# A change to a kernel

A Trainium2 kernel in Tile. Each change is traced through the code before it is run; then its result is given, and at the end why.

## The inputs

From the reference program:

~~~python
kernel_name = 'mk_xattn_ffn_d2_seqx_r4_153a5c'
~~~

The reference program's inputs, by name, type and shape:

~~~text
x: float32 [2, 1024, 256]
ctx_768: float32 [2, 77, 192]
L0_xattn_w_q: float32 [256, 256]
L0_xattn_b_q: float32 [256]
L0_xattn_w_k: float32 [192, 256]
L0_xattn_b_k: float32 [256]
L0_xattn_w_v: float32 [192, 256]
L0_xattn_b_v: float32 [256]
L0_xattn_w_o: float32 [256, 256]
L0_xattn_b_o: float32 [256]
L0_ffn_router_w: float32 [8, 256]
L0_ffn_router_b: float32 [8]
L0_ffn_w1: float32 [8, 256, 1024]
L0_ffn_b1: float32 [8, 1024]
L0_ffn_w2: float32 [8, 1024, 256]
L0_ffn_b2: float32 [8, 256]
L0_ffn_gamma: float32 [256]
L0_ffn_beta: float32 [256]
L1_xattn_ln1_g: float32 [256]
L1_xattn_ln1_b: float32 [256]
L1_xattn_ln2_g: float32 [192]
L1_xattn_ln2_b: float32 [192]
L1_xattn_Wq: float32 [256, 256]
L1_xattn_bq: float32 [256]
L1_xattn_Wk: float32 [192, 256]
L1_xattn_bk: float32 [256]
L1_xattn_Wv: float32 [192, 256]
L1_xattn_bv: float32 [256]
L1_xattn_Wo: float32 [256, 256]
L1_xattn_bo: float32 [256]
L1_ffn_tile_sigs: float32 [8, 32]
L1_ffn_W: float32 [8, 256, 256]
L1_ffn_b: float32 [8, 256]
~~~

## The kernel

This version passes the check below.

~~~python
import math
from contextlib import ExitStack
import concourse.bass as bass
import concourse.tile as tile
from concourse import mybir
from concourse._compat import with_exitstack
from concourse.masks import make_identity
F32 = mybir.dt.float32
AF = mybir.ActivationFunctionType
ALU = mybir.AluOpType
AX = mybir.AxisListType
PSUM = bass.MemoryType.PSUM
P = 128
B, S, D = 2, 1024, 256
L, DC = 77, 192
H, HD = 16, 16
F = 1024
NT, NP = 8, 32
CH = 512
NI = CH // P
NC = B * S // CH
KC = D // P
CK = DC // 2
EPS = 1e-5
C_BQ, C_BK, C_B1, C_G1, C_BE1, C_BQ1, C_BK1, C_BV1, C_G2, C_BE2, C_MASK, C_RANK, N_COL = (
    0, 2, 4, 12, 14, 16, 18, 20, 22, 24, 26, 30, 38,
)
R_BO, R_B2, R_GAMMA, R_BETA, R_BO1, R_BV, N_ROW = range(7)
@with_exitstack
def tile_blocks(ctx: ExitStack, tc: tile.TileContext, a: dict, out: bass.AP):
    nc = tc.nc
    const = ctx.enter_context(tc.tile_pool(name="const", bufs=1))
    work = ctx.enter_context(tc.tile_pool(name="work", bufs=2))
    ps1 = ctx.enter_context(tc.tile_pool(name="ps1", bufs=4, space=PSUM))
    ps2 = ctx.enter_context(tc.tile_pool(name="ps2", bufs=2, space=PSUM))
    def bank(name):
        return ps1.tile([P, 512], F32, tag="bank", name=name)
    def load(name, shape, src, eng=nc.sync):
        t = const.tile(shape, F32, tag=name, name=name)
        eng.dma_start(t, src)
        return t
    def rows_of(w):
        return w.rearrange("(k p) n -> p k n", p=P)
    cx = load("cx", [L, B, DC], a["ctx"].rearrange("b l d -> l b d"))
    x_in = a["x"].rearrange("b s d -> (b s) d").rearrange("(c i p) d -> c p i d", p=P, i=NI)
    xs = [load("x_0", [P, NI, D], x_in[0], nc.scalar)]
    cols = load("cols", [P, N_COL], a["cols"])
    wk = load("wk", [CK, 2, D], a["wk"].rearrange("(k p) n -> p k n", p=CK))
    wv = load("wv", [CK, 2, D], a["wv"].rearrange("(k p) n -> p k n", p=CK))
    rows = load("rows", [P, N_ROW, D], a["rows"].partition_broadcast(P), nc.gpsimd)
    wq = load("wq", [P, KC, D], rows_of(a["wq"]), nc.scalar)
    wo = load("wo", [P, KC, D], rows_of(a["wo"]))
    xs.append(load("x_1", [P, NI, D], x_in[1]))
    w1 = load("w1", [P, KC, F], rows_of(a["w1"][0]))
    w2 = load("w2", [P, F // P, D], rows_of(a["w2"][0]))
    xs += [load(f"x_{c}", [P, NI, D], x_in[c]) for c in range(2, NC)]
    wk1 = load("wk1", [CK, 2, D], a["wk1"].rearrange("(k p) n -> p k n", p=CK))
    wv1 = load("wv1", [CK, 2, D], a["wv1"].rearrange("(k p) n -> p k n", p=CK))
    wqT = load("wqT", [P, KC, D], rows_of(a["wqT"]))
    wo1 = load("wo1", [P, KC, D], rows_of(a["wo1"]))
    sigT = load("sigT", [NP, NT], a["sigT"])
    peT = load("peT", [NP, S], a["peT"])
    bT = load("bT", [NT, D], a["b"])
    wT = load("wT", [P, KC, NT, D], a["wT"].rearrange("(k p) t n -> p k t n", p=P))
    def col(i, p=P):
        return cols[:p, i : i + 1]
    ident = const.tile([P, P], F32, tag="ident", name="ident")
    make_identity(nc, ident)
    mhalf = const.tile([P, NI], F32, tag="mhalf", name="mhalf")
    nc.gpsimd.memset(mhalf, -0.5)
    ones = const.tile([1, P], F32, tag="ones", name="ones")
    nc.gpsimd.memset(ones, 1.0)
    def normed(x, n, d, name, p=P, twice=False):
        st = work.tile([P, NI, nc.vector.BN_STATS_DIM], F32, tag="st", name=f"st_{name}")
        mv = work.tile([P, NI, nc.vector.BN_AGGR_DIM], F32, tag="mv", name=f"mv_{name}")
        rs = work.tile([P, NI], F32, tag="rs", name=f"rs_{name}")
        for i in range(n):
            nc.vector.bn_stats(st[:p, i, :], x[:p, i, :])
            nc.vector.bn_aggr(mv[:p, i, :], st[:p, i, :])
        nc.vector.tensor_scalar(
            rs[:p, :n], mv[:p, :n, 1],
            1.0 + EPS if twice else 1.0, EPS * EPS if twice else EPS, ALU.mult, ALU.add,
        )
        nc.gpsimd.tensor_tensor(rs[:p, :n], rs[:p, :n], mhalf[:p, :n], ALU.pow)
        y = work.tile([P, NI, D], F32, tag="xn", name=f"n_{name}", bufs=3)
        for i in range(n):
            nc.vector.tensor_scalar(
                y[:p, i, :d], x[:p, i, :], mv[:p, i, 0:1], rs[:p, i : i + 1],
                ALU.subtract, ALU.mult,
            )
        return y
    def transposed(x, name):
        y = work.tile([P, KC, CH], F32, tag="xT", name=f"xT_{name}")
        for k in range(KC):
            ps = bank(f"ps_xT_{name}_{k}")
            for i in range(NI):
                nc.tensor.transpose(
                    ps[:, i * P : (i + 1) * P], x[:, i, k * P : (k + 1) * P], ident
                )
            nc.scalar.copy(y[:, k, :], ps)
        return y
    def context_T(x, name, g=None, b=None):
        y = const.tile([CK, 2, B * L], F32, tag=name, name=name)
        ps = bank(f"ps_{name}").rearrange("p (k n) -> p k n", k=2)
        for k in range(2):
            for e in range(B):
                nc.tensor.transpose(
                    ps[:CK, k, e * L : (e + 1) * L],
                    x[:L, e, k * CK : (k + 1) * CK],
                    ident[:L, :L],
                )
        for k in range(2):
            if g is None:
                nc.vector.tensor_copy(y[:, k, :], ps[:CK, k, : B * L])
            else:
                nc.vector.tensor_scalar(
                    y[:, k, :], ps[:CK, k, : B * L], col(g + k, CK), col(b + k, CK),
                    ALU.mult, ALU.add,
                )
        return y
    def projected_T(w, xT, name):
        ps = bank(f"ps_{name}").rearrange("p (g n) -> p g n", g=2)
        for g in range(KC):
            for k in range(2):
                nc.tensor.matmul(
                    ps[:, g, : B * L], w[:, k, g * P : (g + 1) * P], xT[:, k, :],
                    start=k == 0, stop=k == 1,
                )
        return ps
    cxT = context_T(cx, "cxT")
    ps = projected_T(wk, cxT, "k")
    kbd = const.tile([P, B, KC, 4, L], F32, tag="kbd", name="kbd")
    for g in range(KC):
        for h in range(4):
            nc.vector.tensor_scalar(
                kbd[:, :, g, h, :],
                ps[:, g, : B * L].rearrange("p (b l) -> p b l", b=B),
                col(C_BK + g), col(C_MASK + h), ALU.add, ALU.mult,
            )
    vz = const.tile([L, B, H // 2, 2, 2, HD], F32, tag="vz", name="vz")
    nc.gpsimd.memset(vz, 0.0)
    for e in range(B):
        ps = bank(f"ps_v_{e}")
        for k in range(2):
            nc.tensor.matmul(
                ps[:L, :D], cxT[:, k, e * L : (e + 1) * L], wv[:, k, :],
                start=k == 0, stop=k == 1,
            )
        for h in range(2):
            nc.vector.tensor_tensor(
                vz[:, e, :, h, h, :],
                ps[:L, :D].rearrange("p (m h d) -> p m h d", h=2, d=HD)[:, :, h, :],
                rows[:L, R_BV, :].rearrange("p (m h d) -> p m h d", h=2, d=HD)[:, :, h, :],
                ALU.add,
            )
    def second_context():
        n2 = normed(cx, B, DC, "cx", p=L)
        x2T = context_T(n2, "x2T", C_G2, C_BE2)
        kT = const.tile([P, KC, B * L], F32, tag="kT", name="kT")
        vT = const.tile([P, KC, B * L], F32, tag="vT", name="vT")
        for y, w, bias in ((kT, wk1, C_BK1), (vT, wv1, C_BV1)):
            ps = projected_T(w, x2T, f"c{bias}")
            for g in range(KC):
                nc.vector.tensor_scalar(
                    y[:, g, :], ps[:, g, : B * L], col(bias + g), None, ALU.add
                )
        wqk = const.tile([P, KC, B * L], F32, tag="wqk", name="wqk")
        wqkg = const.tile([P, KC, B * L], F32, tag="wqkg", name="wqkg")
        ps = bank("ps_wqk").rearrange("p (g n) -> p g n", g=2)
        for g in range(KC):
            for k in range(KC):
                nc.tensor.matmul(
                    ps[:, g, : B * L], wqT[:, k, g * P : (g + 1) * P], kT[:, k, :],
                    start=k == 0, stop=k == KC - 1,
                )
        for g in range(KC):
            nc.vector.tensor_copy(wqk[:, g, :], ps[:, g, : B * L])
            nc.vector.tensor_scalar(
                wqkg[:, g, :], ps[:, g, : B * L], col(C_G1 + g), None, ALU.mult
            )
        ps = bank("ps_row")
        for k in range(KC):
            nc.tensor.matmul(ps[:1, : B * L], col(C_BQ1 + k), kT[:, k, :], start=k == 0, stop=False)
        for k in range(KC):
            nc.tensor.matmul(
                ps[:1, : B * L], col(C_BE1 + k), wqk[:, k, :], start=False, stop=k == KC - 1
            )
        row = const.tile([1, B * L], F32, tag="row", name="row")
        nc.vector.tensor_copy(row, ps[:1, : B * L])
        vo = const.tile([L, B, D], F32, tag="vo", name="vo")
        ps = bank("ps_vo").rearrange("p (b n) -> p b n", b=B)
        for e in range(B):
            for k in range(KC):
                nc.tensor.matmul(
                    ps[:L, e, :], vT[:, k, e * L : (e + 1) * L], wo1[:, k, :],
                    start=k == 0, stop=k == KC - 1,
                )
        nc.vector.tensor_copy(vo, ps[:L])
        return wqkg, row, vo
    def choices():
        neg = const.tile([NP, NT], F32, tag="neg", name="neg")
        sign = const.tile([NP, NT], F32, tag="sign", name="sign")
        nc.vector.tensor_scalar(neg, sigT, 0.0, None, ALU.is_lt)
        nc.vector.scalar_tensor_tensor(sign, sigT, 0.0, neg, ALU.is_gt, ALU.subtract)
        ns = S // P
        ps = bank("ps_choice")[:, : ns * NT].rearrange("p (s t) -> p s t", t=NT)
        for s in range(ns):
            nc.tensor.matmul(ps[:, s, :], peT[:, s * P : (s + 1) * P], sign, start=True, stop=True)
        top = const.tile([P, ns], F32, tag="top", name="top")
        first = const.tile([P, ns], F32, tag="first", name="first")
        hit = const.tile([P, ns, NT], F32, tag="hit", name="hit")
        oh = const.tile([P, ns, NT], F32, tag="oh", name="oh")
        nc.vector.tensor_reduce(top, ps, AX.X, ALU.max)
        nc.vector.tensor_tensor(
            hit, ps, top.unsqueeze(2).to_broadcast([P, ns, NT]), ALU.is_equal
        )
        rank = cols[:, C_RANK : C_RANK + NT].unsqueeze(1).to_broadcast([P, ns, NT])
        nc.vector.tensor_tensor(hit, hit, rank, ALU.mult)
        nc.vector.tensor_reduce(first, hit, AX.X, ALU.max)
        nc.vector.tensor_tensor(
            oh, hit, first.unsqueeze(2).to_broadcast([P, ns, NT]), ALU.is_equal
        )
        ohT = const.tile([NT, S], F32, tag="ohT", name="ohT")
        for half in range(2):
            ps = bank(f"ps_ohT_{half}")
            for i in range(4):
                nc.tensor.transpose(ps[:NT, i * P : (i + 1) * P], oh[:, half * 4 + i, :], ident)
            nc.vector.tensor_copy(ohT[:, half * 512 : (half + 1) * 512], ps[:NT, :])
        bias = const.tile([P, ns, D], F32, tag="bias", name="bias")
        for m in range(ns // 2):
            ps = bank(f"ps_bias_{m}").rearrange("p (s n) -> p s n", s=2)
            for i in range(2):
                s = 2 * m + i
                nc.tensor.matmul(
                    ps[:, i, :], ohT[:, s * P : (s + 1) * P], bT, start=True, stop=True
                )
            nc.scalar.copy(bias[:, 2 * m : 2 * m + 2, :], ps)
        return oh, bias
    def with_row(y, x, r, op=ALU.add):
        nc.gpsimd.tensor_tensor(y, x, rows[:, r, :].unsqueeze(1).to_broadcast([P, NI, D]), op)
    def attention0(c, x):
        e = c * CH // S
        xT = transposed(normed(x, NI, D, f"a{c}"), f"a{c}")
        with_row(x, x, R_BO)
        qT = work.tile([P, KC, CH], F32, tag="qT", name=f"qT_{c}")
        for g in range(KC):
            ps = bank(f"ps_q_{c}_{g}")
            for k in range(KC):
                nc.tensor.matmul(
                    ps, wq[:, k, g * P : (g + 1) * P], xT[:, k, :],
                    start=k == 0, stop=k == KC - 1,
                )
            nc.scalar.activation(qT[:, g, :], ps, AF.Identity, bias=col(C_BQ + g))
        for i in range(NI):
            tok = slice(i * P, (i + 1) * P)
            pT = work.tile([L, H, P], F32, tag="pT", name=f"pT_{c}_{i}")
            for g in range(KC):
                n = f"{c}_{i}_{g}"
                sc = ps2.tile([P, 2, 512], F32, tag="sc", name=f"sc_{n}")
                for j in range(2):
                    half = slice(j * 64, j * 64 + 64)
                    nc.tensor.matmul(
                        sc[:, j, : 4 * L],
                        qT[half, g, tok],
                        kbd[half, e, g].rearrange("p h l -> p (h l)"),
                        start=True, stop=True,
                    )
                scv = sc[:, :, : 4 * L].rearrange("p j (h l) -> p j h l", l=L)
                mx = work.tile([P, 2, 4], F32, tag="mx", name=f"mx_{n}")
                nc.vector.tensor_reduce(mx, scv, AX.X, ALU.max)
                pr = work.tile([P, 2, 4, L], F32, tag="pr", name=f"pr_{n}", bufs=3)
                nc.vector.tensor_tensor(
                    pr, scv, mx.unsqueeze(3).to_broadcast([P, 2, 4, L]), ALU.subtract
                )
                nc.scalar.activation(pr, pr, AF.Exp, scale=1.0 / math.sqrt(HD))
                sm = work.tile([P, 2, 4], F32, tag="sm", name=f"sm_{n}")
                nc.vector.tensor_reduce(sm, pr, AX.X, ALU.add)
                nc.vector.reciprocal(sm, sm)
                nc.gpsimd.tensor_tensor(
                    pr, pr, sm.unsqueeze(3).to_broadcast([P, 2, 4, L]), ALU.mult
                )
                for j in range(2):
                    ps = bank(f"ps_pT_{n}_{j}")
                    for h in range(4):
                        nc.tensor.transpose(ps[:L, h * P : (h + 1) * P], pr[:, j, h, :], ident)
                    h0 = g * 8 + j * 4
                    nc.scalar.copy(
                        pT[:, h0 : h0 + 4, :], ps[:L].rearrange("p (h t) -> p h t", h=4)
                    )
            ps = bank(f"ps_o_{c}_{i}")
            for g in range(KC):
                for m in range(4):
                    for h in range(2):
                        nc.tensor.matmul(
                            ps[32 * m : 32 * m + 32, g * P : (g + 1) * P],
                            vz[:, e, g * 4 + m, h].rearrange("p a d -> p (a d)"),
                            pT[:, g * 8 + m * 2 + h, :],
                            start=h == 0, stop=h == 1,
                        )
            oT = work.tile([P, KC, P], F32, tag="oT", name=f"oT_{c}_{i}")
            nc.scalar.copy(oT, ps[:, : KC * P].rearrange("p (g t) -> p g t", g=KC))
            ps = bank(f"ps_y_{c}_{i}")
            for g in range(KC):
                nc.tensor.matmul(
                    ps[:, :D], oT[:, g, :], wo[:, g, :], start=g == 0, stop=g == KC - 1
                )
            nc.vector.tensor_tensor(x[:, i, :], ps[:, :D], x[:, i, :], ALU.add)
    def ffn0(c, x):
        t = normed(x, NI, D, f"f{c}")
        tT = transposed(t, f"f{c}")
        tb = work.tile([P, NI, D], F32, tag="tb", name=f"tb_{c}")
        with_row(tb, t, R_B2)
        with_row(x, x, R_BETA)
        hT = []
        for f in range(F // P):
            ps = bank(f"ps_h_{c}_{f}")
            for k in range(KC):
                nc.tensor.matmul(
                    ps, w1[:, k, f * P : (f + 1) * P], tT[:, k, :],
                    start=k == 0, stop=k == KC - 1,
                )
            hT.append(work.tile([P, CH], F32, tag="hT", name=f"hT_{c}_{f}", bufs=12))
            nc.scalar.activation(hT[f], ps, AF.Relu, bias=col(C_B1 + f))
        for i in range(NI):
            ps = bank(f"ps_eo_{c}_{i}")
            for f in range(F // P):
                nc.tensor.matmul(
                    ps[:, :D], hT[f][:, i * P : (i + 1) * P], w2[:, f, :],
                    start=f == 0, stop=f == F // P - 1,
                )
            nc.vector.tensor_tensor(tb[:, i, :], ps[:, :D], tb[:, i, :], ALU.add)
        z = normed(tb, NI, D, f"g{c}")
        with_row(z, z, R_GAMMA, ALU.mult)
        nc.gpsimd.tensor_tensor(x, x, z, ALU.add)
    def attention1(c, x, wqkg, row, vo):
        e = c * CH // S
        keys = slice(e * L, (e + 1) * L)
        xT = transposed(normed(x, NI, D, f"b{c}", twice=True), f"b{c}")
        with_row(x, x, R_BO1)
        ps = bank(f"ps_s1_{c}")
        for i in range(NI):
            to = ps[:, i * L : (i + 1) * L]
            for k in range(KC):
                nc.tensor.matmul(
                    to, xT[:, k, i * P : (i + 1) * P], wqkg[:, k, keys], start=k == 0, stop=False
                )
            nc.tensor.matmul(to, ones, row[:, keys], start=False, stop=True)
        scv = ps[:, : NI * L].rearrange("p (i l) -> p i l", l=L)
        mx = work.tile([P, NI], F32, tag="mx1", name=f"mx1_{c}")
        nc.vector.tensor_reduce(mx, scv, AX.X, ALU.max)
        pr = work.tile([P, NI, L], F32, tag="pr1", name=f"pr1_{c}")
        nc.vector.tensor_tensor(pr, scv, mx.unsqueeze(2).to_broadcast([P, NI, L]), ALU.subtract)
        nc.scalar.activation(pr, pr, AF.Exp, scale=1.0 / math.sqrt(D))
        sm = work.tile([P, NI], F32, tag="sm1", name=f"sm1_{c}")
        nc.vector.tensor_reduce(sm, pr, AX.X, ALU.add)
        nc.vector.reciprocal(sm, sm)
        ps = bank(f"ps_pT1_{c}")
        for i in range(NI):
            nc.tensor.transpose(ps[:L, i * P : (i + 1) * P], pr[:, i, :], ident)
        pT = work.tile([L, CH], F32, tag="pT1", name=f"pT1_{c}")
        nc.scalar.copy(pT, ps[:L])
        for i in range(NI):
            ps = bank(f"ps_y1_{c}_{i}")
            nc.tensor.matmul(
                ps[:, :D], pT[:, i * P : (i + 1) * P], vo[:, e, :], start=True, stop=True
            )
            nc.vector.scalar_tensor_tensor(
                x[:, i, :], ps[:, :D], sm[:, i : i + 1], x[:, i, :], ALU.mult, ALU.add
            )
    def ffn1(c, x, oh, bias):
        s0 = c * NI % (S // P)
        xT = transposed(normed(x, NI, D, f"h{c}"), f"h{c}")
        nc.gpsimd.tensor_tensor(x, x, bias[:, s0 : s0 + NI, :], ALU.add)
        for i in range(NI):
            for m in range(NT // 2):
                ps = bank(f"ps_t_{c}_{i}_{m}")
                for k in range(KC):
                    nc.tensor.matmul(
                        ps,
                        xT[:, k, i * P : (i + 1) * P],
                        wT[:, k, 2 * m : 2 * m + 2, :].rearrange("p t n -> p (t n)"),
                        start=k == 0, stop=k == KC - 1,
                    )
                for u in range(2):
                    nc.vector.scalar_tensor_tensor(
                        x[:, i, :], ps[:, u * D : (u + 1) * D],
                        oh[:, s0 + i, 2 * m + u : 2 * m + u + 1], x[:, i, :],
                        ALU.mult, ALU.add,
                    )
            r0 = c * CH + i * P
            nc.sync.dma_start(out[r0 : r0 + P, :], x[:, i, :])
    second = chosen = None
    for step in range(NC + 3):
        a0, f0, a1, f1 = (c if 0 <= (c := step - n) < NC else None for n in range(4))
        if a0 is not None:
            attention0(a0, xs[a0])
        if f0 is not None:
            ffn0(f0, xs[f0])
        if step == 1:
            second = second_context()
            chosen = choices()
        if a1 is not None:
            attention1(a1, xs[a1], *second)
        if f1 is not None:
            ffn1(f1, xs[f1], *chosen)
def _positions():
    import numpy as np
    pos = np.arange(S, dtype=np.float32)[:, None]
    div = np.exp(np.arange(0, NP, 2, dtype=np.float32) * np.float32(-math.log(10000.0) / NP))
    ang = (pos * div).astype(np.float32)
    pe = np.zeros((S, NP), np.float32)
    pe[:, 0::2] = np.sin(ang)
    pe[:, 1::2] = np.cos(ang)
    rank = np.tile(np.arange(NT, 0, -1, dtype=np.float32), (P, 1))
    mask = (np.arange(P)[:, None] % 64 // HD == np.arange(4)).astype(np.float32)
    return np.ascontiguousarray(pe.T), mask, rank
def _layout(i):
    import numpy as np
    def per_partition(v, p=P):
        v = np.asarray(v).reshape(-1, p).T
        return np.pad(v, ((0, P - p), (0, 0)))
    peT, mask, rank = _positions()
    cols = np.concatenate(
        [per_partition(i[n]) for n in ("L0_xattn_b_q", "L0_xattn_b_k")]
        + [per_partition(np.asarray(i["L0_ffn_b1"])[0])]
        + [
            per_partition(i["L1_xattn_" + n])
            for n in ("ln1_g", "ln1_b", "bq", "bk", "bv")
        ]
        + [per_partition(i["L1_xattn_" + n], CK) for n in ("ln2_g", "ln2_b")]
        + [mask, rank],
        axis=1,
    )
    rows = np.stack(
        [
            np.asarray(i["L0_xattn_b_o"]),
            np.asarray(i["L0_ffn_b2"])[0],
            np.asarray(i["L0_ffn_gamma"]),
            np.asarray(i["L0_ffn_beta"]),
            np.asarray(i["L1_xattn_bo"]),
            np.asarray(i["L0_xattn_b_v"]),
        ]
    )
    return {
        "x": i["x"],
        "ctx": i["ctx_768"],
        "cols": cols,
        "rows": rows,
        "wq": i["L0_xattn_w_q"],
        "wk": i["L0_xattn_w_k"],
        "wv": i["L0_xattn_w_v"],
        "wo": i["L0_xattn_w_o"],
        "w1": i["L0_ffn_w1"],
        "w2": i["L0_ffn_w2"],
        "wqT": np.asarray(i["L1_xattn_Wq"]).T,
        "wk1": i["L1_xattn_Wk"],
        "wv1": i["L1_xattn_Wv"],
        "wo1": i["L1_xattn_Wo"],
        "sigT": np.asarray(i["L1_ffn_tile_sigs"]).T,
        "wT": np.asarray(i["L1_ffn_W"]).transpose(2, 0, 1),
        "b": i["L1_ffn_b"],
        "peT": peT,
    }
def kernel(**inputs):
    import numpy as np
    import concourse.bacc as bacc
    from concourse.bass_utils import run_bass_kernel_spmd
    nc = bacc.Bacc("TRN2", target_bir_lowering=False, num_devices=1)
    arrays, args = {}, {}
    for name, v in _layout(inputs).items():
        v = np.ascontiguousarray(v)
        arrays[f"in_{name}"] = v
        args[name] = nc.dram_tensor(
            f"in_{name}", v.shape, mybir.dt.from_np(v.dtype), kind="ExternalInput"
        ).ap()
    out = nc.dram_tensor("out_0", (B * S, D), F32, kind="ExternalOutput").ap()
    with tile.TileContext(nc) as tc:
        tile_blocks(tc, args, out)
    r = run_bass_kernel_spmd(nc, [arrays], core_ids=[0])
    return r.results[0]["out_0"].reshape(B, S, D)
~~~

## The check

Each version is built for the chip and then run in the instruction-level simulator with its race detector on. The run must end, and the outputs must be finite and agree with the reference within bounds. A version can fail by a data race, a semaphore race, a deadlock, NaN or inf, wrong values, a read of memory that it has not written, or a refusal by the build. The simulator fills memory that was never written with NaN and refuses most reads of bytes that still belong to an earlier tile. Tile gives a tile its slot at its first write; tiles of one tag take their slots in the order in which the code first writes them, while other ready work may be reordered; a deadlock over slots is found when the kernel is built.

## Change 1, to the kernel above

~~~diff
--- before.py
+++ after.py
@@ -4,8 +4,9 @@
 import concourse.tile as tile
 from concourse import mybir
 from concourse._compat import with_exitstack
-from concourse.masks import make_identity
+from concourse.masks import make_identity, make_upper_triangular
 F32 = mybir.dt.float32
+I32 = mybir.dt.int32
 AF = mybir.ActivationFunctionType
 ALU = mybir.AluOpType
 AX = mybir.AxisListType
@@ -16,14 +17,16 @@
 H, HD = 16, 16
 F = 1024
 NT, NP = 8, 32
+NS = S // P
+NB = NS + NT - 1
 CH = 512
 NI = CH // P
 NC = B * S // CH
 KC = D // P
 CK = DC // 2
 EPS = 1e-5
-C_BQ, C_BK, C_B1, C_G1, C_BE1, C_BQ1, C_BK1, C_BV1, C_G2, C_BE2, C_MASK, C_RANK, N_COL = (
-    0, 2, 4, 12, 14, 16, 18, 20, 22, 24, 26, 30, 38,
+C_BQ, C_BK, C_B1, C_G1, C_BE1, C_BQ1, C_BK1, C_BV1, C_G2, C_BE2, C_MASK, C_RANK, C_STEP, C_UPTO, C_BLOCK, C_PART, N_COL = (
+    0, 2, 4, 12, 14, 16, 18, 20, 22, 24, 26, 30, 38, 46, 110, 125, 126,
 )
 R_BO, R_B2, R_GAMMA, R_BETA, R_BO1, R_BV, N_ROW = range(7)
 @with_exitstack
@@ -33,10 +36,15 @@
     work = ctx.enter_context(tc.tile_pool(name="work", bufs=2))
     ps1 = ctx.enter_context(tc.tile_pool(name="ps1", bufs=4, space=PSUM))
     ps2 = ctx.enter_context(tc.tile_pool(name="ps2", bufs=2, space=PSUM))
+    dram = ctx.enter_context(tc.tile_pool(name="dram", bufs=1, space=bass.MemoryType.DRAM))
+    slots = [dram.tile([NB * P, 2 * D], F32, name=f"slots_{e}") for e in range(B)]
     def bank(name):
         return ps1.tile([P, 512], F32, tag="bank", name=name)
-    def load(name, shape, src, eng=nc.sync):
-        t = const.tile(shape, F32, tag=name, name=name)
+    def load(name, shape, src, eng=nc.sync, tag=None, bufs=None):
+        if tag is None:
+            t = const.tile(shape, F32, tag=name, name=name)
+        else:
+            t = work.tile(shape, F32, tag=tag, name=name, bufs=bufs)
         eng.dma_start(t, src)
         return t
     def rows_of(w):
@@ -45,8 +53,12 @@
     x_in = a["x"].rearrange("b s d -> (b s) d").rearrange("(c i p) d -> c p i d", p=P, i=NI)
     xs = [load("x_0", [P, NI, D], x_in[0], nc.scalar)]
     cols = load("cols", [P, N_COL], a["cols"])
-    wk = load("wk", [CK, 2, D], a["wk"].rearrange("(k p) n -> p k n", p=CK))
-    wv = load("wv", [CK, 2, D], a["wv"].rearrange("(k p) n -> p k n", p=CK))
+    wk = load(
+        "wk", [CK, 2, D], a["wk"].rearrange("(k p) n -> p k n", p=CK), tag="blk", bufs=4
+    )
+    wv = load(
+        "wv", [CK, 2, D], a["wv"].rearrange("(k p) n -> p k n", p=CK), tag="blk", bufs=4
+    )
     rows = load("rows", [P, N_ROW, D], a["rows"].partition_broadcast(P), nc.gpsimd)
     wq = load("wq", [P, KC, D], rows_of(a["wq"]), nc.scalar)
     wo = load("wo", [P, KC, D], rows_of(a["wo"]))
@@ -54,23 +66,36 @@
     w1 = load("w1", [P, KC, F], rows_of(a["w1"][0]))
     w2 = load("w2", [P, F // P, D], rows_of(a["w2"][0]))
     xs += [load(f"x_{c}", [P, NI, D], x_in[c]) for c in range(2, NC)]
-    wk1 = load("wk1", [CK, 2, D], a["wk1"].rearrange("(k p) n -> p k n", p=CK))
-    wv1 = load("wv1", [CK, 2, D], a["wv1"].rearrange("(k p) n -> p k n", p=CK))
-    wqT = load("wqT", [P, KC, D], rows_of(a["wqT"]))
-    wo1 = load("wo1", [P, KC, D], rows_of(a["wo1"]))
+    wk1 = load(
+        "wk1", [CK, 2, D], a["wk1"].rearrange("(k p) n -> p k n", p=CK), tag="both", bufs=5
+    )
+    wv1 = load(
+        "wv1", [CK, 2, D], a["wv1"].rearrange("(k p) n -> p k n", p=CK), tag="both", bufs=5
+    )
+    wqT = load("wqT", [P, KC, D], rows_of(a["wqT"]), tag="both", bufs=5)
+    wo1 = load("wo1", [P, KC, D], rows_of(a["wo1"]), tag="both", bufs=5)
     sigT = load("sigT", [NP, NT], a["sigT"])
-    peT = load("peT", [NP, S], a["peT"])
-    bT = load("bT", [NT, D], a["b"])
-    wT = load("wT", [P, KC, NT, D], a["wT"].rearrange("(k p) t n -> p k t n", p=P))
+    peT = load("peT", [NP, S], a["peT"], tag="xn", bufs=3)
     def col(i, p=P):
         return cols[:p, i : i + 1]
     ident = const.tile([P, P], F32, tag="ident", name="ident")
     make_identity(nc, ident)
     mhalf = const.tile([P, NI], F32, tag="mhalf", name="mhalf")
     nc.gpsimd.memset(mhalf, -0.5)
-    ones = const.tile([1, P], F32, tag="ones", name="ones")
+    ones = const.tile([P, P], F32, tag="ones", name="ones")
     nc.gpsimd.memset(ones, 1.0)
-    def normed(x, n, d, name, p=P, twice=False):
+    below = const.tile([P, P], F32, tag="below", name="below")
+    make_upper_triangular(nc, below, val=1.0, diag=False)
+    groups = {}
+    def scatter(to, index, rows_in, group, last):
+        i = nc.gpsimd.indirect_dma_start(
+            out=to, out_offset=bass.IndirectOffsetOnAxis(ap=index, axis=0),
+            in_=rows_in, in_offset=None, bounds_check=last, oob_is_err=False,
+        )
+        for other in groups.setdefault(group, []):
+            tc.declare_no_dep(i.ins, other, reason="no row is written twice")
+        groups[group].append(i.ins)
+    def normed(x, n, d, name, p=P, twice=False, out=None):
         st = work.tile([P, NI, nc.vector.BN_STATS_DIM], F32, tag="st", name=f"st_{name}")
         mv = work.tile([P, NI, nc.vector.BN_AGGR_DIM], F32, tag="mv", name=f"mv_{name}")
         rs = work.tile([P, NI], F32, tag="rs", name=f"rs_{name}")
@@ -82,10 +107,13 @@
             1.0 + EPS if twice else 1.0, EPS * EPS if twice else EPS, ALU.mult, ALU.add,
         )
         nc.gpsimd.tensor_tensor(rs[:p, :n], rs[:p, :n], mhalf[:p, :n], ALU.pow)
-        y = work.tile([P, NI, D], F32, tag="xn", name=f"n_{name}", bufs=3)
+        y = None
+        if out is None:
+            y = work.tile([P, NI, D], F32, tag="xn", name=f"n_{name}", bufs=3)
+            out = [y[:p, i, :d] for i in range(n)]
         for i in range(n):
             nc.vector.tensor_scalar(
-                y[:p, i, :d], x[:p, i, :], mv[:p, i, 0:1], rs[:p, i : i + 1],
+                out[i], x[:p, i, :], mv[:p, i, 0:1], rs[:p, i : i + 1],
                 ALU.subtract, ALU.mult,
             )
         return y
@@ -156,15 +184,15 @@
     def second_context():
         n2 = normed(cx, B, DC, "cx", p=L)
         x2T = context_T(n2, "x2T", C_G2, C_BE2)
-        kT = const.tile([P, KC, B * L], F32, tag="kT", name="kT")
-        vT = const.tile([P, KC, B * L], F32, tag="vT", name="vT")
+        kT = work.tile([P, KC, B * L], F32, tag="hT", name="kT", bufs=10)
+        vT = work.tile([P, KC, B * L], F32, tag="hT", name="vT", bufs=10)
         for y, w, bias in ((kT, wk1, C_BK1), (vT, wv1, C_BV1)):
             ps = projected_T(w, x2T, f"c{bias}")
             for g in range(KC):
                 nc.vector.tensor_scalar(
                     y[:, g, :], ps[:, g, : B * L], col(bias + g), None, ALU.add
                 )
-        wqk = const.tile([P, KC, B * L], F32, tag="wqk", name="wqk")
+        wqk = work.tile([P, KC, B * L], F32, tag="hT", name="wqk", bufs=10)
         wqkg = const.tile([P, KC, B * L], F32, tag="wqkg", name="wqkg")
         ps = bank("ps_wqk").rearrange("p (g n) -> p g n", g=2)
         for g in range(KC):
@@ -202,40 +230,95 @@
         sign = const.tile([NP, NT], F32, tag="sign", name="sign")
         nc.vector.tensor_scalar(neg, sigT, 0.0, None, ALU.is_lt)
         nc.vector.scalar_tensor_tensor(sign, sigT, 0.0, neg, ALU.is_gt, ALU.subtract)
-        ns = S // P
-        ps = bank("ps_choice")[:, : ns * NT].rearrange("p (s t) -> p s t", t=NT)
-        for s in range(ns):
+        ps = bank("ps_choice")[:, : NS * NT].rearrange("p (s t) -> p s t", t=NT)
+        for s in range(NS):
             nc.tensor.matmul(ps[:, s, :], peT[:, s * P : (s + 1) * P], sign, start=True, stop=True)
-        top = const.tile([P, ns], F32, tag="top", name="top")
-        first = const.tile([P, ns], F32, tag="first", name="first")
-        hit = const.tile([P, ns, NT], F32, tag="hit", name="hit")
-        oh = const.tile([P, ns, NT], F32, tag="oh", name="oh")
+        top = const.tile([P, NS], F32, tag="top", name="top")
+        first = const.tile([P, NS], F32, tag="first", name="first")
+        hit = const.tile([P, NS, NT], F32, tag="hit", name="hit")
+        oh = const.tile([P, NS, NT], F32, tag="oh", name="oh")
         nc.vector.tensor_reduce(top, ps, AX.X, ALU.max)
         nc.vector.tensor_tensor(
-            hit, ps, top.unsqueeze(2).to_broadcast([P, ns, NT]), ALU.is_equal
-        )
-        rank = cols[:, C_RANK : C_RANK + NT].unsqueeze(1).to_broadcast([P, ns, NT])
+            hit, ps, top.unsqueeze(2).to_broadcast([P, NS, NT]), ALU.is_equal
+        )
+        rank = cols[:, C_RANK : C_RANK + NT].unsqueeze(1).to_broadcast([P, NS, NT])
         nc.vector.tensor_tensor(hit, hit, rank, ALU.mult)
         nc.vector.tensor_reduce(first, hit, AX.X, ALU.max)
         nc.vector.tensor_tensor(
-            oh, hit, first.unsqueeze(2).to_broadcast([P, ns, NT]), ALU.is_equal
-        )
-        ohT = const.tile([NT, S], F32, tag="ohT", name="ohT")
-        for half in range(2):
-            ps = bank(f"ps_ohT_{half}")
-            for i in range(4):
-                nc.tensor.transpose(ps[:NT, i * P : (i + 1) * P], oh[:, half * 4 + i, :], ident)
-            nc.vector.tensor_copy(ohT[:, half * 512 : (half + 1) * 512], ps[:NT, :])
-        bias = const.tile([P, ns, D], F32, tag="bias", name="bias")
-        for m in range(ns // 2):
-            ps = bank(f"ps_bias_{m}").rearrange("p (s n) -> p s n", s=2)
-            for i in range(2):
-                s = 2 * m + i
-                nc.tensor.matmul(
-                    ps[:, i, :], ohT[:, s * P : (s + 1) * P], bT, start=True, stop=True
-                )
-            nc.scalar.copy(bias[:, 2 * m : 2 * m + 2, :], ps)
-        return oh, bias
+            oh, hit, first.unsqueeze(2).to_broadcast([P, NS, NT]), ALU.is_equal
+        )
+        tid = const.tile([P, NS], I32, tag="tid", name="tid")
+        nc.vector.tensor_scalar(tid, first, -1.0, float(NT), ALU.mult, ALU.add)
+        bias = const.tile([P, NS, D], F32, tag="bias", name="bias")
+        for s in range(NS):
+            nc.gpsimd.indirect_dma_start(
+                out=bias[:, s, :], out_offset=None, in_=a["b"],
+                in_offset=bass.IndirectOffsetOnAxis(ap=tid[:, s : s + 1], axis=0),
+            )
+        ps = bank("ps_before")[:, : (NS + 1) * NT].rearrange("p (s t) -> p s t", t=NT)
+        for s in range(NS):
+            for r in range(s + 1):
+                nc.tensor.matmul(
+                    ps[:, s, :], ones if r < s else below, oh[:, r, :], start=r == 0, stop=r == s
+                )
+        for r in range(NS):
+            nc.tensor.matmul(ps[:, NS, :], ones, oh[:, r, :], start=r == 0, stop=r == NS - 1)
+        steps = cols[:, C_STEP : C_STEP + NS].unsqueeze(1).to_broadcast([P, NT, NS])
+        full = const.tile([P, NT, NS], F32, tag="full", name="full")
+        blocks = const.tile([P, NT], F32, tag="blocks", name="blocks")
+        nc.vector.tensor_tensor(
+            full, ps[:, NS, :].unsqueeze(2).to_broadcast([P, NT, NS]), steps, ALU.is_gt
+        )
+        nc.vector.tensor_reduce(blocks, full, AX.X, ALU.add)
+        upto = const.tile([P, NT, NT], F32, tag="upto", name="upto")
+        end = const.tile([P, NT], F32, tag="end", name="end")
+        nc.vector.tensor_tensor(
+            upto, blocks.unsqueeze(1).to_broadcast([P, NT, NT]),
+            cols[:, C_UPTO : C_UPTO + NT * NT].rearrange("p (t u) -> p t u", t=NT), ALU.mult,
+        )
+        nc.vector.tensor_reduce(end, upto, AX.X, ALU.add)
+        begin = const.tile([P, NT], F32, tag="begin", name="begin")
+        nc.vector.tensor_tensor(begin, end, blocks, ALU.subtract)
+        nc.vector.tensor_scalar(begin, begin, float(P), None, ALU.mult)
+        at = const.tile([P, NS, NT], F32, tag="at", name="at")
+        slot = const.tile([P, NS], F32, tag="slot", name="slot")
+        to = const.tile([P, NS], I32, tag="to", name="to")
+        nc.vector.tensor_tensor(
+            at, ps[:, :NS, :], begin.unsqueeze(1).to_broadcast([P, NS, NT]), ALU.add
+        )
+        nc.vector.tensor_tensor(at, at, oh, ALU.mult)
+        nc.vector.tensor_reduce(slot, at, AX.X, ALU.add)
+        nc.vector.tensor_copy(to, slot)
+        ids = const.tile([P, NS], I32, tag="ids", name="ids")
+        nc.gpsimd.iota(ids, pattern=[[P, NS]], base=0, channel_multiplier=1)
+        fill = const.tile([P, NB], I32, tag="fill", name="fill")
+        nc.gpsimd.memset(fill, B * S * 4)
+        pos_d = dram.tile([NB * P, 1], I32, name="pos_d")
+        nc.sync.dma_start(pos_d.rearrange("(p j) one -> p (j one)", j=NB), fill)
+        for s in range(NS):
+            scatter(pos_d, to[:, s : s + 1], ids[:, s : s + 1], "pos", NB * P - 1)
+        pos = const.tile([P, B, NB], I32, tag="pos", name="pos")
+        with nc.allow_non_contiguous_dma(reason="one position each"):
+            nc.sync.dma_start(pos[:, 0, :], pos_d.rearrange("(j p) one -> p (j one)", p=P))
+        for e in range(1, B):
+            nc.vector.tensor_scalar(pos[:, e, :], pos[:, 0, :], float(e * S), None, ALU.add)
+        past = const.tile([P, NB, NT], F32, tag="past", name="past")
+        which = const.tile([P, NB], F32, tag="which", name="which")
+        row = const.tile([P, NB], I32, tag="row_w", name="row_w")
+        nc.vector.tensor_tensor(
+            past, cols[:, C_BLOCK : C_BLOCK + NB].unsqueeze(2).to_broadcast([P, NB, NT]),
+            end.unsqueeze(1).to_broadcast([P, NB, NT]), ALU.is_ge,
+        )
+        nc.vector.tensor_reduce(which, past, AX.X, ALU.add)
+        nc.vector.tensor_scalar(which, which, float(NT - 1), float(P), ALU.min, ALU.mult)
+        nc.vector.tensor_scalar(row, which, col(C_PART), None, ALU.add)
+        wb = const.tile([P, NB, KC * D], F32, tag="wb", name="wb")
+        for j in range(NB):
+            nc.gpsimd.indirect_dma_start(
+                out=wb[:, j, :], out_offset=None, in_=a["wrow"],
+                in_offset=bass.IndirectOffsetOnAxis(ap=row[:, j : j + 1], axis=0),
+            )
+        return to, pos, bias, wb
     def with_row(y, x, r, op=ALU.add):
         nc.gpsimd.tensor_tensor(y, x, rows[:, r, :].unsqueeze(1).to_broadcast([P, NI, D]), op)
     def attention0(c, x):
@@ -253,9 +336,11 @@
             nc.scalar.activation(qT[:, g, :], ps, AF.Identity, bias=col(C_BQ + g))
         for i in range(NI):
             tok = slice(i * P, (i + 1) * P)
-            pT = work.tile([L, H, P], F32, tag="pT", name=f"pT_{c}_{i}")
+            pTs = []
             for g in range(KC):
                 n = f"{c}_{i}_{g}"
+                pT = work.tile([L, H // 2, P], F32, tag="pT", name=f"pT_{n}", bufs=3)
+                pTs.append(pT)
                 sc = ps2.tile([P, 2, 512], F32, tag="sc", name=f"sc_{n}")
                 for j in range(2):
                     half = slice(j * 64, j * 64 + 64)
@@ -283,9 +368,8 @@
                     ps = bank(f"ps_pT_{n}_{j}")
                     for h in range(4):
                         nc.tensor.transpose(ps[:L, h * P : (h + 1) * P], pr[:, j, h, :], ident)
-                    h0 = g * 8 + j * 4
                     nc.scalar.copy(
-                        pT[:, h0 : h0 + 4, :], ps[:L].rearrange("p (h t) -> p h t", h=4)
+                        pT[:, j * 4 : j * 4 + 4, :], ps[:L].rearrange("p (h t) -> p h t", h=4)
                     )
             ps = bank(f"ps_o_{c}_{i}")
             for g in range(KC):
@@ -294,7 +378,7 @@
                         nc.tensor.matmul(
                             ps[32 * m : 32 * m + 32, g * P : (g + 1) * P],
                             vz[:, e, g * 4 + m, h].rearrange("p a d -> p (a d)"),
-                            pT[:, g * 8 + m * 2 + h, :],
+                            pTs[g][:, m * 2 + h, :],
                             start=h == 0, stop=h == 1,
                         )
             oT = work.tile([P, KC, P], F32, tag="oT", name=f"oT_{c}_{i}")
@@ -308,7 +392,7 @@
     def ffn0(c, x):
         t = normed(x, NI, D, f"f{c}")
         tT = transposed(t, f"f{c}")
-        tb = work.tile([P, NI, D], F32, tag="tb", name=f"tb_{c}")
+        tb = work.tile([P, NI, D], F32, tag="tb", name=f"tb_{c}", bufs=1)
         with_row(tb, t, R_B2)
         with_row(x, x, R_BETA)
         hT = []
@@ -319,7 +403,7 @@
                     ps, w1[:, k, f * P : (f + 1) * P], tT[:, k, :],
                     start=k == 0, stop=k == KC - 1,
                 )
-            hT.append(work.tile([P, CH], F32, tag="hT", name=f"hT_{c}_{f}", bufs=12))
+            hT.append(work.tile([P, CH], F32, tag="hT", name=f"hT_{c}_{f}", bufs=10))
             nc.scalar.activation(hT[f], ps, AF.Relu, bias=col(C_B1 + f))
         for i in range(NI):
             ps = bank(f"ps_eo_{c}_{i}")
@@ -344,7 +428,7 @@
                 nc.tensor.matmul(
                     to, xT[:, k, i * P : (i + 1) * P], wqkg[:, k, keys], start=k == 0, stop=False
                 )
-            nc.tensor.matmul(to, ones, row[:, keys], start=False, stop=True)
+            nc.tensor.matmul(to, ones[:1, :], row[:, keys], start=False, stop=True)
         scv = ps[:, : NI * L].rearrange("p (i l) -> p i l", l=L)
         mx = work.tile([P, NI], F32, tag="mx1", name=f"mx1_{c}")
         nc.vector.tensor_reduce(mx, scv, AX.X, ALU.max)
@@ -367,29 +451,38 @@
             nc.vector.scalar_tensor_tensor(
                 x[:, i, :], ps[:, :D], sm[:, i : i + 1], x[:, i, :], ALU.mult, ALU.add
             )
-    def ffn1(c, x, oh, bias):
-        s0 = c * NI % (S // P)
-        xT = transposed(normed(x, NI, D, f"h{c}"), f"h{c}")
-        nc.gpsimd.tensor_tensor(x, x, bias[:, s0 : s0 + NI, :], ALU.add)
-        for i in range(NI):
-            for m in range(NT // 2):
-                ps = bank(f"ps_t_{c}_{i}_{m}")
-                for k in range(KC):
-                    nc.tensor.matmul(
-                        ps,
-                        xT[:, k, i * P : (i + 1) * P],
-                        wT[:, k, 2 * m : 2 * m + 2, :].rearrange("p t n -> p (t n)"),
-                        start=k == 0, stop=k == KC - 1,
-                    )
-                for u in range(2):
-                    nc.vector.scalar_tensor_tensor(
-                        x[:, i, :], ps[:, u * D : (u + 1) * D],
-                        oh[:, s0 + i, 2 * m + u : 2 * m + u + 1], x[:, i, :],
-                        ALU.mult, ALU.add,
-                    )
-            r0 = c * CH + i * P
-            nc.sync.dma_start(out[r0 : r0 + P, :], x[:, i, :])
+    def to_slots(c, x, to, bias):
+        e, s0 = divmod(c * NI, NS)
+        both = [
+            work.tile([P, 2, D], F32, tag="both", name=f"both_{c}_{i}", bufs=5) for i in range(NI)
+        ]
+        normed(x, NI, D, f"h{c}", out=[y[:, 0, :] for y in both])
+        for i, y in enumerate(both):
+            nc.gpsimd.tensor_tensor(y[:, 1, :], x[:, i, :], bias[:, s0 + i, :], ALU.add)
+            scatter(
+                slots[e], to[:, s0 + i : s0 + i + 1], y.rearrange("p a d -> p (a d)"),
+                f"slots{e}", NB * P - 1,
+            )
+    def block(e, j, pos, wb):
+        n = f"{e}_{j}"
+        y = work.tile([P, 2, D], F32, tag="blk", name=f"blk_{n}", bufs=4)
+        nc.sync.dma_start(y.rearrange("p a d -> p (a d)"), slots[e][j * P : (j + 1) * P, :])
+        ps = bank(f"ps_yT_{n}")
+        for k in range(KC):
+            nc.tensor.transpose(ps[:, k * P : (k + 1) * P], y[:, 0, k * P : (k + 1) * P], ident)
+        yT = work.tile([P, KC * P], F32, tag="yT", name=f"yT_{n}")
+        nc.scalar.copy(yT, ps[:, : KC * P])
+        ps = bank(f"ps_t_{n}")
+        for k in range(KC):
+            nc.tensor.matmul(
+                ps[:, :D], yT[:, k * P : (k + 1) * P], wb[:, j, k * D : (k + 1) * D],
+                start=k == 0, stop=k == KC - 1,
+            )
+        r = work.tile([P, D], F32, tag="res", name=f"res_{n}", bufs=3)
+        nc.vector.tensor_tensor(r, ps[:, :D], y[:, 1, :], ALU.add)
+        scatter(out, pos[:, e, j : j + 1], r, "out", B * S - 1)
     second = chosen = None
+    ready = []
     for step in range(NC + 3):
         a0, f0, a1, f1 = (c if 0 <= (c := step - n) < NC else None for n in range(4))
         if a0 is not None:
@@ -402,7 +495,14 @@
         if a1 is not None:
             attention1(a1, xs[a1], *second)
         if f1 is not None:
-            ffn1(f1, xs[f1], *chosen)
+            to, pos, bias, wb = chosen
+            to_slots(f1, xs[f1], to, bias)
+            if (f1 + 1) * NI % NS == 0:
+                ready += [(f1 * NI // NS, j) for j in range(NB)]
+            now = len(ready) if step == NC + 2 else 8
+            for e, j in ready[:now]:
+                block(e, j, pos, wb)
+            del ready[:now]
 def _positions():
     import numpy as np
     pos = np.arange(S, dtype=np.float32)[:, None]
@@ -411,15 +511,19 @@
     pe = np.zeros((S, NP), np.float32)
     pe[:, 0::2] = np.sin(ang)
     pe[:, 1::2] = np.cos(ang)
-    rank = np.tile(np.arange(NT, 0, -1, dtype=np.float32), (P, 1))
     mask = (np.arange(P)[:, None] % 64 // HD == np.arange(4)).astype(np.float32)
-    return np.ascontiguousarray(pe.T), mask, rank
+    t = np.arange(NT)
+    same = np.concatenate(
+        [NT - t, P * np.arange(NS), (t[None, :] <= t[:, None]).reshape(-1), np.arange(NB)]
+    ).astype(np.float32)
+    part = np.arange(P, dtype=np.float32)[:, None]
+    return np.ascontiguousarray(pe.T), np.concatenate([mask, np.tile(same, (P, 1)), part], axis=1)
 def _layout(i):
     import numpy as np
     def per_partition(v, p=P):
         v = np.asarray(v).reshape(-1, p).T
         return np.pad(v, ((0, P - p), (0, 0)))
-    peT, mask, rank = _positions()
+    peT, shapes = _positions()
     cols = np.concatenate(
         [per_partition(i[n]) for n in ("L0_xattn_b_q", "L0_xattn_b_k")]
         + [per_partition(np.asarray(i["L0_ffn_b1"])[0])]
@@ -428,7 +532,7 @@
             for n in ("ln1_g", "ln1_b", "bq", "bk", "bv")
         ]
         + [per_partition(i["L1_xattn_" + n], CK) for n in ("ln2_g", "ln2_b")]
-        + [mask, rank],
+        + [shapes],
         axis=1,
     )
     rows = np.stack(
@@ -457,7 +561,11 @@
         "wv1": i["L1_xattn_Wv"],
         "wo1": i["L1_xattn_Wo"],
         "sigT": np.asarray(i["L1_ffn_tile_sigs"]).T,
-        "wT": np.asarray(i["L1_ffn_W"]).transpose(2, 0, 1),
+        "wrow": np.asarray(i["L1_ffn_W"])
+        .transpose(0, 2, 1)
+        .reshape(NT, KC, P, D)
+        .transpose(0, 2, 1, 3)
+        .reshape(NT * P, KC * D),
         "b": i["L1_ffn_b"],
         "peT": peT,
     }
~~~

### Trace

1. The hunks in order.
- Constants: NS = 8, NB = 15; the column table grows to 126.
- A DRAM pool holds `slots_0`, `slots_1` of [1920, 512].
- `load` may use a work tag: wk, wv go to `blk` (4); wk1, wv1, wqT, wo1 to `both` (5); peT to `xn` (3).
- wT and bT go. `ones` becomes [P, P]; `below` and `scatter` are added; `normed` takes `out`.
- kT, vT, wqk move to `hT`, now 10 deep.
- `choices` computes a sorted placement and gathers bias and weights.
- pT becomes two halves, 3 deep; tb is 1 deep.
- `ffn1` is replaced by `to_slots` and `block`; the driver queues blocks.
- The host side adds the column table and `wrow`.

2. Does the column table agree with its offsets? Mask takes 26..29, `NT - t` 30..37, steps 38..45, the 8x8 table 46..109, blocks 110..124, part 125. `same` concatenates the middle four in that order, and the return puts the mask before them and part after. N_COL = 126 agrees.

3. Does SBUF hold it? In bytes per partition, for const:
- cx 1536, x 16384, cols 512, rows 6144, wq and wo 4096, w1 and w2 16384: 45056.
- sigT 32, ident, ones and below 1536, mhalf 32: 46656.
- cxT 1248, kbd 4928, vz 4096, x2T 1248, wqkg 1248, row 640, vo 2048: 62112.
- The choice tiles: neg to tid 672, bias 8192, small tiles 1760, wb 15 * 512 * 4 = 30720: 103456.

For work:
- blk 8192, both 10240, xn 12288, st/mv/rs about 320, xT 8192, hT 20480, qT 8192: 67904.
- pT 12288, pr 7392, mx and sm 128, oT 2048, tb 4096: 93856.
- mx1 and sm1 128, pr1 2496, pT1 4096, yT 2048, res 3072: 105696.

The total is 209152. The Trainium skill (SBUF) gives about 208 KiB usable, 212992 bytes. It fits with about 3,700 spare, taking 6 floats for the BN statistics, a constant not printed. PSUM stays at four banks plus two tiles of two banks, eight in all.

4. Can a shared tag lock up?
- `xn`: peT takes one of three slots until `choices` at step 1. n_a0, n_a1, n_f0, n_g0 and n_cx pass through the other two; each one's readers precede the write that needs its slot.
- `hT`: ffn0(0) takes eight, kT the ninth, vT the tenth; wqk needs hT_0_0, whose last reader is ffn0's output loop, already in the code.
- `both`: four weights and both_0_0 fill five; both_0_1 takes wk1's slot, free after second_context at step 1, and `to_slots` first runs at step 3.
- `blk`: wk and wv are read before the loop; later blocks free theirs at the residual add.
- pT: `pTs` holds two and the depth is three, and both are read by ps_o of the same i. tb at depth one waits for `normed(tb...)` and nothing later.

No cycle appears.

5. Is the placement arithmetic right? `oh` is one-hot, since ranks are distinct and `first` is at least 1. `below` with diag=False is taken as strictly upper, so as lhsT it counts earlier partitions; for s = 0 only `below` runs, for s = 7 seven `ones` and one `below`. Each PSUM group in ps_before closes before the next opens, so a later start clearing bits harms nothing. `full` counts j with count > 128j, the ceiling. `end` is the inclusive sum and `begin = (end - blocks) * 128`. The blocks total at most 15, so slots stay below 1920. All values are small integers, exact in fp32 and in the int32 output.

6. Are gathers legal? `tid` is 0..7 into b's 8 rows. `which` is clamped to 7 and times 128 plus the partition gives at most 1023, and `wrow` has 1024 rows of 512, matching wb[:, j, :]. Its layout (t, p) by (k, n) matches `wb[:, j, k * D : (k + 1) * D]` against the transposed k half. `row_w` is distinct from the tag `row`. All GpSimd operands are in SBUF or DRAM.

7. Are the scatters ordered? The pos scatters come after the fill, which writes the same DRAM tile. Dependencies are dropped only between scatters, whose live rows are disjoint. Whether a reader then waits on every member of the group rests on the builder's tracking, which is not printed. Nothing printed shows a lost reader edge.

8. Does the driver cover all blocks? Step 3 does to_slots(0) and no block. Step 4 does to_slots(1), queues 15 and runs 8. Step 5 runs the remaining 7. Step 6 does to_slots(3), queues 15 and runs all. Every out row is named once by `pos`; unused positions hold 8192 or 9216, above the bound 2047, and are skipped with `oob_is_err=False`.

9. Who writes every row that `block` reads? Writers of `slots[e]` are the scatters in `to_slots` alone: two chunks of 4 x 128, hence 1024 rows. The reader is `nc.sync.dma_start(y..., slots[e][j * P : (j + 1) * P, :])` for j = 0..14, hence 1920 rows. For any choice, 896 rows of each `slots` tile are read with no earlier write. `pos_d` gets a fill; `slots` gets none, and no memset or DMA touches it before. The count is independent of data: even if all tokens choose one tile, blocks 8 to 14 are wholly unwritten.

10. Does the out-of-bounds index close this? It drops the result row only at the end. Before that, the sync DMA has read the bytes, and the PE transpose, `nc.scalar.copy(yT...)`, the matmul and the add into `r` have used them. With NaN in unwritten memory, `y`, `yT` and `r` would carry NaN for those tokens. If the transpose moves data and the matmul keeps tokens apart, valid rows remain clean, so final output alone might be finite. The check nevertheless names a read of unwritten memory as a failure.

11. Weighing. Space, slot order, indices and arithmetic hold. The surviving fault is certain on every schedule: `block` reads padding rows of `slots` that nothing writes. The first contact is the DMA read itself at step 4, ahead of any NaN in compute. The forecast is a refused read of unwritten memory. The doubt is whether DRAM tiles are held to that rule, in which case the skipped scatter would let it pass, or NaN would be reported on the way.

Verdict before the run: it reads memory that it has not written, or goes out of bounds (chance of passing: 36 in 100).

### Result

The version produced NaN or inf.

~~~text
NonfiniteError: slots_0_69 has 22528 nan elements, 34.375%
~~~

## Trying a fix

Step 9 found this fault. In the message, 22528 at 34.375% makes 65536 elements, one [128, 512] block read of `slots_0`; 22528 is 44 rows of 512, likely one block's padding. The 69 is likely a name suffix. Both `slots` need a fill before their scatters.

~~~diff
--- before.py
+++ after.py
@@ -77,4 +77,11 @@
     sigT = load("sigT", [NP, NT], a["sigT"])
     peT = load("peT", [NP, S], a["peT"], tag="xn", bufs=3)
+    zero = work.tile([P, 2 * D], F32, tag="both", name="zero", bufs=5)
+    nc.gpsimd.memset(zero, 0.0)
+    for e in range(B):
+        nc.sync.dma_start(
+            slots[e].rearrange("(j p) n -> p j n", p=P),
+            zero.unsqueeze(1).to_broadcast([P, NB, 2 * D]),
+        )
     def col(i, p=P):
         return cols[:p, i : i + 1]
~~~

Each fill writes 15 * 128 = 1920 rows, all that `block` reads, before any scatter. `zero` takes the fifth `both` slot at 2048 bytes, so SBUF does not grow; the four weights and `zero` are released before `to_slots` at step 3. The scatters come after the fill, which writes the same DRAM tile, as with `pos_d`. The risks are the repeated DMA source and a hidden ordering fault among scatters and their readers. Chance of passing: 82 in 100.

The patched version passed the check.

The pass confirms that filling both `slots` tiles before the scatters ends the NaN report; the patched version was not run on a chip. The patch cures the fault: every row that `block` reads now has a write. It keeps the whole change and adds a memset, two DMAs and a brief use of a `both` slot. A const tile of 2048 bytes would also fit the roughly 3,700 spare bytes of step 3. That the 69 is a name suffix remains a guess.

## Why change 1 failed

The check's text gives the deciding rule: memory never written holds NaN, so every row of a scratch tile that is read needs a write first, padding included. Before the change no such scratch existed: `ffn1` worked on rows of `x` that a load had written in full, and stored them straight to `out`. What unwritten DRAM holds on a chip, and whether a NaN in one row would reach other tokens through the transpose, which the Trainium skill (TensorE) gives as `out = in.T @ identity`, stays unsettled here.

The trace in hindsight. Step 9 decided it, and its arithmetic holds. Step 11 is wrong in "a refused read of unwritten memory": the run ended with a report of NaN, which its own closing doubt allowed for, and the result shows that DRAM tiles get the NaN fill too. Step 10's separation of tokens in the transpose stays open. Step 7 rests on dependency tracking that is not printed, and step 5 on an assumed meaning of `diag=False`; the patched version keeps both and passed.

To carry over. When a change scatters rows into a padded scratch buffer and then reads whole blocks of it, count rows written against rows read; dropping the padding results at the end does not initialise the padding inputs.
